# A change to a kernel

A Trainium2 kernel in raw Bass. Each change is traced through the code before it is run; then its result is given, and at the end why.

## The inputs

From the reference program:

~~~python
kernel_name = 'mk_seq_preln_d2_jaxref_r8_a732f0'
~~~

The reference program's inputs, by name, type and shape:

~~~text
L0_attn_resid_pre: float32 [2, 512, 256]
L0_attn_W_Q: float32 [16, 256, 128]
L0_attn_W_K: float32 [16, 256, 128]
L0_attn_W_V: float32 [16, 256, 128]
L0_attn_W_O: float32 [16, 128, 256]
L0_attn_b_Q: float32 [16, 128]
L0_attn_b_K: float32 [16, 128]
L0_attn_b_V: float32 [16, 128]
L0_attn_b_O: float32 [256]
L0_ffn_gate_weight: float32 [16, 256]
L0_ffn_expert_bias: float32 [16]
L0_ffn_gate_proj: float32 [16, 128, 256]
L0_ffn_up_proj: float32 [16, 128, 256]
L0_ffn_down_proj: float32 [16, 256, 128]
L0_ffn_shared_gate: float32 [128, 256]
L0_ffn_shared_up: float32 [128, 256]
L0_ffn_shared_down: float32 [256, 128]
L1_attn_q_w: float32 [256, 256]
L1_attn_k_w: float32 [256, 256]
L1_attn_v_w: float32 [256, 256]
L1_attn_q_b: float32 [256]
L1_attn_k_b: float32 [256]
L1_attn_v_b: float32 [256]
L1_attn_out_w: float32 [256, 256]
L1_attn_out_b: float32 [256]
L1_ffn_gate_w: float32 [16, 256]
L1_ffn_expert_bias: float32 [16]
L1_ffn_w_gate: float32 [16, 128, 256]
L1_ffn_w_up: float32 [16, 128, 256]
L1_ffn_w_down: float32 [16, 256, 128]
L1_ffn_sw_gate: float32 [128, 256]
L1_ffn_sw_up: float32 [128, 256]
L1_ffn_sw_down: float32 [256, 128]
~~~

## The kernel

This version passes the check below. Parts that the changes do not touch are left out, as marked.

~~~python
import itertools
from contextlib import ExitStack
import numpy as np
import concourse.bass as bass
from concourse import mybir
ALU = mybir.AluOpType
ACT = mybir.ActivationFunctionType
AX = mybir.AxisListType
F32 = mybir.dt.float32
F32R = mybir.dt.float32r
BF16 = mybir.dt.bfloat16
P = 128
B, S, D = 2, 512, 256
T = B * S
# ... lines 15 to 22 left out
E, I = 16, 128
# ... lines 24 to 43 left out
def build_program(nc, a, out):
    es = ExitStack()
    with es:
# ... lines 47 to 61 left out
        xT_hi = sb("xT_hi", [P, DC, T], F32R)
# ... lines 63 to 108 left out
        def ffn_small(r):
# ... lines 110 to 131 left out
            r.cwT = sb("cwT", [E, S])
# ... lines 133 to 173 left out
        ps = es.enter_context(nc.psum_tensor("ps", [P, 8, BANK], F32))
# ... lines 175 to 203 left out
        def ln_bank(k, h, c):
            if (k, h) in RING_T:
                return BANK_OF["xT", DC * (2 * k + h) + c]
            return {(0, 0): (4, 7), (0, 1): (0, 1), (1, 0): (5, 6), (1, 1): (0, 1), (3, 1): (2, 3)}[k, h][c]
        def ln_low(dve, k, h):
            for c in range(DC):
                g = DC * h + c
                dve.wait_ge(sem("xT_hi"), 2 * DC * k + g + 1)
                dve.tensor_tensor(xT_lo[:, c, h * S:(h + 1) * S], ps[:, ln_bank(k, h, c), :],
                                  fp(xT_hi[:, c, h * S:(h + 1) * S]), ALU.subtract).then_inc(sem("xT_lo"), 1)
# ... lines 214 to 221 left out
        def ln_pe(pe, k, halves=(0, 1)):
            if k == 0:
                pe.wait_ge(sem("ident"), 16)
            for h in halves:
                for c in range(DC):
                    pe.wait_ge(sem("xn"), k * NT + QT * (h + 1))
                    if (k, h) in RING_T:
                        bank_wait(pe, "xT", DC * (2 * k + h) + c)
# ... lines 230 to 233 left out
        def ln_act(act, k, halves=(0, 1)):
            for half in halves:
                for c in range(DC):
                    act.wait_ge(sem("xT_ps"), 2 * DC * k + DC * half + c + 1)
                    act.activation(xT_hi[:, c, half * S:(half + 1) * S], ps[:, ln_bank(k, half, c), :], ACT.Copy).then_inc(sem("xT_hi"), 1)
# ... lines 239 to 249 left out
        def a0_pe(pe, i):
            if valid(i + 2, N0):
# ... lines 252 to 254 left out
                for t in range(2):
                    wait(pe, "q_rot", of_pair(n, t))
                    for j in range(3 * DC):
                        c, (pw, px) = j // 3, PARTS[j % 3]
                        if known(i) and n == 0 and t == 0 and j % 3 != 1:
                            pe.wait_ge(sem("xT_lo" if px else "xT_hi"), c + 1)
                        last = pe.matmul(ps[:, 5 + t, :], wqk[pw][:, t, c, :], (xT_hi, xT_lo)[px][:, c, b * S:(b + 1) * S],
# ... lines 262 to 304 left out
            if valid(pair_head(i), N0):
# ... lines 306 to 310 left out
                for t2 in range(2):
                    t = 2 * odd() + t2
                    for j in range(3 * DC):
                        c, (pw, px) = j // 3, PARTS[j % 3]
                        last = pe.matmul(ps[:, 2, t2 * D:(t2 + 1) * D], (xT_hi, xT_lo)[px][:, c, b * S + t * P:b * S + (t + 1) * P],
# ... lines 316 to 587 left out
        def warm(pe, count, bank, src):
            for _ in range(count):
                pe.matmul(ps[:, bank, :], src[:, 0:P], src[:, 0:S], start=True, stop=True)
# ... lines 591 to 599 left out
        def a0_at_pe(pe, i):
            if i == -2:
# ... lines 602 to 609 left out
                warm(pe, 7, 3, ones_r)
# ... lines 611 to 613 left out
            if i == N0 - 2:
                pe.wait_ge(sem("sgn"), of_tile(N0, 1))
                logits(pe, 0, 0)
# ... lines 617 to 729 left out
        PER_LAYER = {"gw_ld": 16, "ebias_ld": 32, "gw_hi": 1, "gw_lo": 1, "score_ps": 2, "score_e": 2, "scoreT_ps": 2, "score_rd": 2, "cw": 2, "cwT_ps": 2, "cwT": 2,
# ... lines 731 to 737 left out
        def half_of(t, h):
            return t[:, h * S:(h + 1) * S]
# ... lines 740 to 764 left out
        def ffn_sp_run(sp, f):
# ... lines 766 to 771 left out
            def cw_store(h):
                wait_f(sp, f, "cwT", h + 1)
                sp.dma_start(half_of(cw_dram[f], h), small.cwT[:, :]).then_inc(sem("cw_st"), 16)
# ... lines 775 to 793 left out
        def logits(pe, f, h):
# ... lines 795 to 797 left out
            if (f, h) == (1, 0):
                bank_wait(pe, "logits", 0)
            for j in range(3 * DC):
                c, (pw, px) = j // 3, PARTS[j % 3]
                last = pe.matmul(ps[0:E, Y_BANK[f, h][0], :], small.gw[pw][:, c, :], half_of((xT_hi, xT_lo)[px][:, c, :], h),
                                 start=j == 0, stop=j == 3 * DC - 1)
            last.then_inc(sem("score_ps"), 1)
        def score_turn(pe, f, h):
            wait_f(pe, f, "score_e", h + 1)
            if (f, h) == (1, 0):
                bank_wait(pe, "scoreT", 0)
# ... lines 809 to 811 left out
        def cw_turn(pe, f, h):
# ... lines 813 to 815 left out
            if (f, h) == (1, 0):
                bank_wait(pe, "cwT", 0)
# ... lines 818 to 820 left out
        def cw_spread(pe, i):
            pe.wait_ge(sem("cwT"), 1)
# ... lines 823 to 826 left out
            pe.matmul(ps[:, SPREAD_BANK[r], :], ident[0:E, r:r + 1].broadcast_to([E, P]), small.cwT[:, :],
# ... lines 828 to 835 left out
        def gate(pe, f, i):
# ... lines 837 to 842 left out
            if (f, i) == (1, M):
                wait_f(pe, f, "cwT", 2)
            for j in range(3 * DC):
                c, (pw, px) = j // 3, PARTS[j % 3]
                last = pe.matmul(ps[:, gu_pair(f, i)[0], :], ff[f].ew[pw][:, i % EW_SLOTS, c * P:(c + 1) * P],
                                 half_of((xT_hi, xT_lo)[px][:, c, :], h), start=j == 0, stop=j == 3 * DC - 1)
            last.then_inc(sem("gate"), 1)
        def up(pe, f, i):
            m, h = ITEMS[i]
            wait_f(pe, f, "gu", gu_before(f, i))
            for j in range(3 * DC):
                c, (pw, px) = j // 3, PARTS[j % 3]
                last = pe.matmul(ps[:, gu_pair(f, i)[1], :], ff[f].ew[pw][:, i % EW_SLOTS, (DC + c) * P:(DC + c + 1) * P],
                                 half_of((xT_hi, xT_lo)[px][:, c, :], h), start=j == 0, stop=j == 3 * DC - 1)
            last.then_inc(sem("up"), 1)
        def down(pe, f, i):
            m, h = ITEMS[i]
            wait_f(pe, f, "hid_lo", i + 1)
            if m == 0:
                wait_f(pe, f, "score_rd", h + 1)
                wait_f(pe, f, "cwT", h + 1 if (f, h) != (0, 0) else 0)
# ... lines 864 to 871 left out
        def row_pe(pe, f, i):
# ... lines 873 to 889 left out
            if i == LOGIT_AT[f]:
                logits(pe, f, 1)
# ... lines 892 to 935 left out
        def cw_take(act, f, h):
            wait_f(act, f, "cwT_ps", h + 1)
            if 2 * f + h > 0:
                act.wait_ge(sem("cw_st"), 16 * (2 * f + h))
            act.activation(small.cwT[:, :], ps[0:E, CWT_BANK[f, h], :], ACT.Copy).then_inc(sem("cwT"), 1)
# ... lines 941 to 1105 left out
                        then(dve.tensor_tensor(r.pairsum[:, :, col:col + n], grp[:, :, 0:n], grp[:, :, gap:GSIZE], ALU.add))
                    prev()
                    then(dve.tensor_reduce(r.gscore[:, :, :].rearrange("p t g -> p (t g)"), r.pairsum[:, :, :], AX.X, ALU.max))
                    yield
                    prev()
                    ranked(QT, GROUPS, r.gscore[:, :, :], r.ggt[:, :, :], r.geq[:, :, :], lower4[:, :], r.grank[:, :])
                    then(dve.tensor_scalar(r.gkeep[:, :], r.grank[:, :], float(GROUP_KEEP), None, ALU.is_lt))
                    prev()
                    then(dve.tensor_scalar(r.gpen[:, :], r.gkeep[:, :], BIG, -BIG, ALU.mult, ALU.add))
                    msk = r.masked[:, :, :].rearrange("p t (g i) -> p (t g) i", i=GSIZE)
                    over = [P, QT * GROUPS, GSIZE]
                    then(dve.tensor_tensor(msk, grp, r.gkeep[:, :].unsqueeze(2).broadcast_to(over), ALU.mult))
                    prev()
                    then(dve.tensor_tensor(msk, msk, r.gpen[:, :].unsqueeze(2).broadcast_to(over), ALU.add))
                    prev()
                    value = r.masked
                yield
                for t in range(QT):
                    then(dve.max(out=r.best[:, t, :], in_=value[:, t, :]))
                prev()
                least = r.best[:, :, TOPK - 1:TOPK].broadcast_to([P, QT, E])
                then(dve.tensor_tensor(r.above[:, :, :], value[:, :, :], least, ALU.is_gt))
                then(dve.tensor_tensor(runs[0][:, :, E:], value[:, :, :], least, ALU.is_equal))
                prev()
                then(dve.tensor_reduce(r.nabove[:, :], r.above[:, :, :], AX.X, ALU.add))
                for k in range(4):
                    gap = 1 << k
                    then(dve.tensor_tensor(runs[k + 1][:, :, E:], runs[k][:, :, E:], runs[k][:, :, E - gap:2 * E - gap], ALU.add))
                    prev()
                yield
                then(dve.tensor_tensor(r.fits[:, :, :], runs[4][:, :, E:], r.nabove[:, :].unsqueeze(2).broadcast_to([P, QT, E]), ALU.add))
                prev()
                then(dve.scalar_tensor_tensor(out=r.fits[:, :, :], in0=r.fits[:, :, :], scalar=float(TOPK), in1=runs[0][:, :, E:],
                                              op0=ALU.is_le, op1=ALU.mult))
                prev()
                then(dve.tensor_tensor(r.chosen[:, :, :], r.above[:, :, :], r.fits[:, :, :], ALU.add))
                prev()
                then(dve.tensor_tensor(r.chosen[:, :, :], r.chosen[:, :, :], score, ALU.mult))
                prev()
                then(dve.tensor_reduce(r.wsum[:, :], r.chosen[:, :, :], AX.X, ALU.add))
                prev()
                then(dve.tensor_scalar(r.wsume[:, :], r.wsum[:, :], RENORM_EPS[f], None, ALU.add))
                prev()
                then(dve.reciprocal(r.wrec[:, :], r.wsume[:, :]))
                prev()
                dve.scalar_tensor_tensor(out=r.cw[:, h, :, :], in0=r.chosen[:, :, :], scalar=ROUTE_SCALE[f],
                                         in1=r.wrec[:, :].unsqueeze(2).broadcast_to([P, QT, E]),
                                         op0=ALU.mult, op1=ALU.mult).then_inc(sem("cw"), 1)
                yield
        GROUPS1 = [(t, mt, h) for h in range(2) for mt in range(DC) for t in range(2)]
        QUADS = N1 // 2
        HEADS = 4
        TILES = QUADS * HEADS * QT
        STEPS = QUADS * QT
        SLOTS = 6
        LEAD = 7
        WARM_MAX = range(26, 32)
        LOW_DVE = 4
        S_BANKS = 3
        S_BANK = (3, 0, 1)
        PV_BANK = 2
        TAKEN_AT, ZT_AT, ZC_AT = 1, 1, 2
        ZT_TAIL, ZC_TAIL = 2, 3
        ROW_STATS, ROW_T = 19, 20
        ROW_GROUP = {21: ((0, 0), (0, 1)), 22: ((1, 0), (1, 1)), 23: ((2, 0), (2, 1)), 24: ((3, 0),), 25: ((3, 1),)}
        ROW_V = {25: 0, 26: 1}
        ROW_HIGH = {22: 0, 23: 1, 24: 2, 26: 3}
        ROW_LEAD = {27: -7, 28: -6, 29: -5, 30: -4, 31: -3, 32: -2, NI: -1}
        ROW_STACK = {23: 0, 24: 1, 26: 2, 27: 3}
        ROW_LOADS = {25: (0, 4), 29: (4, SLOTS)}
        ROW_BO, ROW_ONE = 27, 8
        STEP_T1 = 3
        STEP_GROUP = {(4, 1): (4, 0), (4, 3): (4, 1), (5, 1): (5, 0), (5, 3): (5, 1), (7, 2): (6, 0), (8, 2): (6, 1),
                      (9, 3): (7, 0), (10, 3): (7, 1)}
        STEP_HIGH = {5: 4, 6: 5, 9: 6, 11: 7}
        STEP_V = {(12, 2): 2, (13, 2): 3}
        STEP_BO = 6
        STEP_Y = {19: (0, 1), 20: (2, 3)}
        STEP_LN, STEP_T0, STEP_LOGIT = 21, 24, 25
        STEP_SPLIT = {21: 0, 22: 1, 23: 2, 27: 3, 28: 4}
# ... lines 1186 to 1191 stand in the diff
        def head_rows(quad, j, count):
            pair = 2 * quad + j // 2
            return pair % SLOTS, slice(j % 2 * STK, j % 2 * STK + count)
        def has_tile(k):
            return k + LEAD < TILES // HEADS
        def taken_at(k, j):
            return (k + 3) // QT if j == TAKEN_AT and (k + 3) % QT == 0 and 0 <= k + 3 < STEPS else None
        def zT_at(k, j):
            return k // QT - 1 if j == ZT_AT and k % QT == 1 and k > QT else None
        def zc_at(k, j):
            return k // QT // 2 - 1 if j == ZC_AT and k % QT == 2 and k > QT and k // QT % 2 == 0 else None
        ROW_RING = (2, 3, 4, 7)
        STEP_RING = (4, 5, 6, 7)
        LATE_BANK = {("zT", 5): 4, ("zc", 2): 7, ("zT", 6): 7, ("logits", 0): 4, ("scoreT", 0): 7, ("cwT", 0): 7}
        def bank_order():
            order = []
            def step(k, j):
                if has_tile(k):
                    order.append(("max", HEADS * (k + LEAD) + j))
                if taken_at(k, j) is not None:
                    order.append(("taken", taken_at(k, j)))
                if zT_at(k, j) is not None:
                    order.append(("zT", zT_at(k, j)))
                if zc_at(k, j) is not None:
                    order.append(("zc", zc_at(k, j)))
                if (k, j) in STEP_GROUP:
                    order.append(("qk", 2 * STEP_GROUP[k, j][0] + STEP_GROUP[k, j][1]))
                if (k, j) in STEP_V:
                    order.append(("v", STEP_V[k, j]))
            for i in range(ROW_T, NI + 1):
                for j in range(2):
                    if i in ROW_LEAD:
                        step(ROW_LEAD[i], j)
                if i == ROW_T:
                    order.extend(("xT", 2 * DC * 2 + c) for c in range(DC))
                order.extend(("qk", 2 * g + sw) for g, sw in ROW_GROUP.get(i, ()))
                if i in ROW_V:
                    order.append(("v", ROW_V[i]))
                for j in range(2, HEADS):
                    if i in ROW_LEAD:
                        step(ROW_LEAD[i], j)
            rows = len(order)
            for k in range(STEPS):
                for j in range(HEADS):
                    step(k, j)
                order.extend(("y", t) for t in STEP_Y.get(k, ()))
                if k == STEP_T1:
                    order.extend(("xT", 2 * DC * 2 + DC + c) for c in range(DC))
                if k == STEP_T0:
                    order.extend(("xT", 2 * DC * 3 + c) for c in range(DC))
                if k == STEP_LOGIT:
                    order.append(("logits", 0))
                    order.append(("scoreT", 0))
                if k == STEP_CWT:
                    order.append(("cwT", 0))
            banks, n = {}, 0
            for place, entry in enumerate(order):
                if entry in LATE_BANK:
                    banks[entry] = LATE_BANK[entry]
                    continue
                if place == rows:
                    n = 0
                banks[entry] = (ROW_RING if place < rows else STEP_RING)[n % 4]
                n += 1
            return order, banks
        ORDER, BANK_OF = bank_order()
        DONE_BY = {"max": "max", "taken": "nmT", "zT": "znT", "zc": "zc", "qk": "rs", "v": "v1", "y": "y_add", "xT": "xT_lo",
                   "logits": "score_e", "scoreT": "score_rd", "cwT": "cwT"}
        def bank_wait(eng, kind, n):
            place = ORDER.index((kind, n))
            same = [entry for entry in ORDER[:place] if BANK_OF[entry] == BANK_OF[kind, n]]
            if same:
                kind, n = same[-1]
                eng.wait_ge(sem(DONE_BY[kind]), n + 1 + (2 if kind in ("logits", "scoreT", "cwT") else 0))
        ONES_AT = {4: (0, 0), 5: (0, 1), 6: (1, 0), 7: (1, 1)}
        W1_LOAD_AT = {7 + part: part for part in range(6)}
        TAB1_AT = 14
        W1_AT = {11 + 2 * part: part for part in range(5)}
        def stack(sp, g):
            t, mt, h = GROUPS1[g]
# ... lines 1272 to 1313 left out
        def loads_after(sp, quad):
            sp.wait_ge(sem("st_ps"), HEADS * QT * (quad + 1))
# ... lines 1316 to 1337 left out
        def group_pe(pe, g, sw):
            t, mt, h = GROUPS1[g]
            bank_wait(pe, "qk", 2 * g + sw)
# ... lines 1341 to 1345 left out
            for j in range(3 * DC):
                ch, (pw, px) = j // 3, PARTS[j % 3]
                last = pe.matmul(ps[:, BANK_OF["qk", 2 * g + sw], :], w1[pw][:, 2 * t + sw, ch, mt * P:(mt + 1) * P],
                                 half_of((xT_hi, xT_lo)[px][:, ch, :], h), start=j == 0, stop=j == 3 * DC - 1)
            last.then_inc(sem("qk1_ps"), 1)
        def v_pe(pe, v):
            bank_wait(pe, "v", v)
            pe.wait_ge(sem("w1_lo"), 5)
            for t2 in range(2):
                t = 2 * v + t2
                for j in range(3 * DC):
                    ch, (pw, px) = j // 3, PARTS[j % 3]
                    last = pe.matmul(ps[:, BANK_OF["v", v], t2 * D:(t2 + 1) * D], (xT_hi, xT_lo)[px][:, ch, t * P:(t + 1) * P],
                                     w1[pw][:, 4, ch, :], start=j == 0, stop=j == 3 * DC - 1)
            last.then_inc(sem("v1_ps"), 1)
        def maximum_pe(pe, n):
# ... lines 1362 to 1365 left out
            bank_wait(pe, "max", n)
            if n in WARM_MAX:
                warm(pe, 2, BANK_OF["max", n], xT_hi[:, 0, :])
            pe.matmul(ps[:, BANK_OF["max", n], :], qs[rows, slot, qi * P:(qi + 1) * P], ks[rows, slot, :],
                      start=True, stop=True).then_inc(sem("s1"), 1)
        def taken_pe(pe, quad):
            pe.wait_ge(sem("nm_lo"), quad + 1)
            bank_wait(pe, "taken", quad)
            pe.transpose(ps[0:2 * HEADS * QT, BANK_OF["taken", quad], 0:P], fp(nm_s[:, quad % 2, :]), ident[:, :]
                         ).then_inc(sem("nmT_ps"), 1)
        def zT_pe(pe, quad):
            pe.wait_ge(sem("zst"), quad + 1)
            if quad < QUADS - 1:
                bank_wait(pe, "zT", quad)
            bank = BANK_OF["zT", quad] if quad < QUADS - 1 else ZT_TAIL
            for i in range(QT):
                last = pe.transpose(ps[:, bank, i * P:(i + 1) * P], zst[:, quad % 2, i * P:(i + 1) * P], ident[:, :])
            last.then_inc(sem("zT"), 1)
        def zc_pe(pe, ch):
            pe.wait_ge(sem("znT"), 2 * ch + 2)
            if ch < B * DC - 1:
                bank_wait(pe, "zc", ch)
            bank = BANK_OF["zc", ch] if ch < B * DC - 1 else ZC_TAIL
            for i in range(QT):
                last = pe.transpose(ps[:, bank, i * P:(i + 1) * P], znT[:, i, :, :].rearrange("p a b -> p (a b)"), ident[:, :])
            last.then_inc(sem("zcT"), 1)
        def slot_pe(pe, k, j):
            if has_tile(k):
                maximum_pe(pe, HEADS * (k + LEAD) + j)
            if taken_at(k, j) is not None:
                taken_pe(pe, taken_at(k, j))
            if zT_at(k, j) is not None:
                zT_pe(pe, zT_at(k, j))
            if zc_at(k, j) is not None:
                zc_pe(pe, zc_at(k, j))
            if (k, j) in STEP_GROUP:
                group_pe(pe, *STEP_GROUP[k, j])
            if (k, j) in STEP_V:
                v_pe(pe, STEP_V[k, j])
        def a1_row_pe(pe, i, part):
            if part == 1:
                for g, sw in ROW_GROUP.get(i, ()):
                    group_pe(pe, g, sw)
                if i in ROW_V:
                    v_pe(pe, ROW_V[i])
            if i in ROW_LEAD:
                for j in (0, 1) if part == 0 else (2, 3):
                    slot_pe(pe, ROW_LEAD[i], j)
        def y_pe(pe, t, bank, col):
            for ch in range(DC):
                last = pe.matmul(ps[:, bank, col:col + D], zc[:, t // QT * DC + ch, t % QT * P:(t % QT + 1) * P], w1_raw[:, 5, ch, :],
                                 start=ch == 0 and col == 0, stop=ch == DC - 1, skip_group_check=True)
            last.then_inc(sem("y1"), 1)
        def pv_pe(pe, s, j):
            quad, kt = divmod(s, QT)
            if s == 0 and j == 0:
                pe.wait_ge(sem("max"), HEADS * LEAD)
            if kt == 0 and j == 0:
                pe.wait_ge(sem("vx_one"), quad // QT + 1)
                wait(pe, "zst", quad)
                pe.wait_ge(sem("v1"), quad // QT * 2 + 2)
            pe.wait_ge(sem("e1"), HEADS * s + j + 1)
            pe.matmul(ps[2 * DH1 * j:2 * DH1 * (j + 1), PV_BANK, :], vx[quad // QT][:, kt, HEADS * (quad % QT) + j, :],
                      e1[:, s % 2 * HEADS + j, :], start=kt == 0, stop=kt == QT - 1, skip_group_check=True).then_inc(sem("pv1"), 1)
        def a1_last_pv(pe):
            for j in range(HEADS):
                pv_pe(pe, STEPS - 1, j)
        def a1_tail_pe(pe, i):
            if i == TAIL_ZT:
                pe.wait_ge(sem("e1"), HEADS * STEPS)
                zT_pe(pe, QUADS - 1)
            if i == TAIL_ZC:
                zc_pe(pe, B * DC - 1)
            if i == TAIL_Y:
                pe.wait_ge(sem("zc"), B * DC)
                for t in range(QT):
                    y_pe(pe, QT + t, t // 2, t % 2 * D)
        def a1_pe(pe):
            def scores(n):
                s, j = divmod(n, HEADS)
                quad, kt = divmod(s, QT)
                slot_at, rows = head_rows(quad, j, ROWS_M)
                if kt == 0 and j == 0:
                    pe.wait_ge(sem(f"nm_st{quad % 2}"), 64 * (quad // 2 + 1))
                if n == 0:
                    pe.wait_ge(sem("max"), HEADS * (LEAD - 1) + 1)
                elif n < S_BANKS:
                    pe.wait_ge(sem("x_add"), 6 + n)
                wait(pe, "e1", n - S_BANKS + 1)
                pe.matmul(ps[:, S_BANK[n % S_BANKS], :], ks[rows, slot_at, kt * P:(kt + 1) * P], qs[rows, slot_at, :],
                          start=True, stop=True).then_inc(sem("st_ps"), 1)
            for n in range(S_BANKS):
                scores(n)
            for s in range(STEPS):
                if s > 0:
                    for j in range(HEADS):
# ... lines 1462 to 1467 stand in the diff
                    if (s, j) == (STEP_LOGIT, 2):
                        logits(pe, 1, 0)
                    if (s, j) == (STEP_LOGIT + 1, 0):
                        score_turn(pe, 1, 0)
                    if item is not None and j == 0:
                        gate(pe, 1, item)
                    if item is not None and j == 2:
                        up(pe, 1, item)
                for n, t in enumerate(STEP_Y.get(s, ())):
                    if t == 0:
                        pe.wait_ge(sem("zc"), DC)
                        pe.wait_ge(sem("w1_ld2"), 32)
                    bank_wait(pe, "y", t)
                    y_pe(pe, t, BANK_OF["y", t], 0)
                if s == STEP_T1:
                    ln_pe(pe, 2, (1,))
                if s == STEP_T0:
                    ln_pe(pe, 3, (0,))
                if s == STEP_CWT:
                    cw_turn(pe, 1, 0)
                if item in (3, 4):
                    down(pe, 1, item - 3)
        def high(act, g):
            t, mt, h = GROUPS1[g]
            act.wait_ge(sem("rr"), g + 1)
            if g == 4:
                act.wait_ge(sem("stk_st"), 16 * 3 * 4)
            act.activation(qk1[0][:, t, mt, :], rr[:, g % 2, :], ACT.Copy).then_inc(sem("qk1_hi"), 1)
        def take(act, quad):
            act.wait_ge(sem("nmT_ps"), quad + 1)
            wait(act, f"nm_st{quad % 2}", 64 * (quad // 2))
            act.activation(nmT[:, quad % 2, :], ps[0:2 * HEADS * QT, BANK_OF["taken", quad], 0:P], ACT.Copy).then_inc(sem("nmT"), 1)
        def chunk(act, ch):
            act.wait_ge(sem("zcT"), ch + 1)
            act.activation(zc[:, ch, :], ps[:, BANK_OF["zc", ch] if ch < B * DC - 1 else ZC_TAIL, :], ACT.Copy).then_inc(sem("zc"), 1)
        def read_out(act, quad):
            act.wait_ge(sem("pv1"), HEADS * QT * (quad + 1))
            wait(act, "zT", quad - 1)
            act.activation(zst[:, quad % 2, :], ps[:, PV_BANK, :], ACT.Copy).then_inc(sem("zst"), 1)
        def w1_high(act, part):
            act.wait_ge(sem(f"w1_ld{part // 2}"), 32)
            act.activation(w1[0][:, part, :, :], w1_raw[:, part, :, :], ACT.Copy).then_inc(sem("w1_hi"), 1)
        def w1_low(dve, part):
            dve.wait_ge(sem("w1_hi"), part + 1)
            dve.tensor_tensor(w1[1][:, part, :, :], w1_raw[:, part, :, :], fp(w1[0][:, part, :, :]),
                              ALU.subtract).then_inc(sem("w1_lo"), 1)
        def a1_row_act(act, i):
            if i in W1_AT:
                w1_high(act, W1_AT[i])
            if i == ROW_T:
                ln_act(act, 2, (0,))
            if i in ROW_HIGH:
                high(act, ROW_HIGH[i])
            if i in ROW_LEAD and taken_at(ROW_LEAD[i], TAKEN_AT) is not None:
                take(act, taken_at(ROW_LEAD[i], TAKEN_AT))
        def a1_tail_act(act, i):
            if i == TAIL_ZC:
                chunk(act, B * DC - 1)
        def a1_act(act):
            for s in range(STEPS):
                for j in range(HEADS):
                    n = HEADS * s + j
                    act.wait_ge(sem("st_ps"), n + 1)
                    wait(act, "pv1", HEADS * (s - 2) + j + 1)
                    act.activation(e1[:, s % 2 * HEADS + j, :], ps[:, S_BANK[n % S_BANKS], :], ACT.Exp, scale=SCALE1).then_inc(sem("e1"), 1)
                    if j == 1 and s % QT == 0 and s > 0:
                        read_out(act, s // QT - 1)
                if taken_at(s, TAKEN_AT) is not None:
                    take(act, taken_at(s, TAKEN_AT))
                if zc_at(s, ZC_AT) is not None:
                    chunk(act, zc_at(s, ZC_AT))
                if s in STEP_HIGH:
                    high(act, STEP_HIGH[s])
                if s == STEP_T1:
                    ln_act(act, 2, (1,))
                if s == STEP_T0:
                    ln_act(act, 3, (0,))
                if s == STEP_LOGIT:
                    score_exp(act, 1, 0)
                if s == STEP_CWT:
# ... lines 1548 to 1608 left out
        def group_dve(dve, g, sw):
# ... lines 1610 to 1615 left out
            dve.scalar_tensor_tensor(out=dst[:, g % 2, :], in0=ps[:, BANK_OF["qk", 2 * g + sw], :],
                                     scalar=b1[:, 2 * t + sw, mt:mt + 1], in1=table[:, :],
                                     op0=ALU.add, op1=ALU.mult).then_inc(sem("rs"), 1)
        def v_dve(dve, v):
            dve.wait_ge(sem("v1_ps"), v + 1)
            dve.tensor_tensor(vx[v // 2][:, v % 2 * 2:v % 2 * 2 + 2, :, 0:DH1],
                              ps[:, BANK_OF["v", v], :].rearrange("p (t h d) -> p t h d", t=2, h=H1),
                              bv1[:, :].rearrange("p (h d) -> p h d", h=H1).unsqueeze(1).broadcast_to([P, 2, H1, DH1]),
                              ALU.add).then_inc(sem("v1"), 1)
        def maximum_dve(dve, n):
# ... lines 1626 to 1628 left out
            dve.tensor_reduce(nm1[:, quad % 2, col:col + 1], ps[:, BANK_OF["max", n], :], AX.X, ALU.max,
                              negate=True).then_inc(sem("max"), 1)
            if n % (HEADS * QT) == HEADS * QT - 1:
# ... lines 1632 to 1637 left out
        def normal(dve, quad):
            zt = ps[:, BANK_OF["zT", quad] if quad < QUADS - 1 else ZT_TAIL, :].rearrange("p (i j d) -> p i j d", i=QT, j=HEADS)
# ... lines 1640 to 1643 left out
            dve.tensor_tensor(znT[:, :, quad % 2, :].rearrange("p i (j d) -> p i j d", j=HEADS), zt[:, :, :, 0:DH1],
                              rd[:, :, :].unsqueeze(3).broadcast_to([P, QT, HEADS, DH1]), ALU.mult).then_inc(sem("znT"), 1)
        def slot_dve(dve, k, j):
            if has_tile(k):
                maximum_dve(dve, HEADS * (k + LEAD) + j)
# ... lines 1649 to 1681 left out
        def a1_dve(dve):
# ... lines 1683 to 1690 left out
            for s in range(STEPS):
                for j in range(HEADS):
# ... lines 1693 to 1697 left out
                for t in STEP_Y.get(s, ()):
                    if t == 0:
                        dve.wait_ge(sem("x_bo"), 1)
                    y_add(t, BANK_OF["y", t])
# ... lines 1702 to 1706 left out
                if STEP_LOGIT < s <= STEP_LOGIT + 2:
# ... lines 1708 to 1716 left out
                if s == STEP_LOGIT + 2:
# ... lines 1718 to 1743 left out
        def _(pe):
            pe.wait_ge(sem("ones"), 1)
            warm(pe, 14, 7, ones_r)
            pe.wait_ge(sem("ln_rstd"), 1)
            warm(pe, 5, 7, ones_r)
# ... lines 1749 to 1820 left out
def kernel(**inputs):
# ... lines 1822 to 1825 left out
    aps = {k[3:]: nc.dram_tensor(k, v.shape, mybir.dt.from_np(v.dtype), kind="ExternalInput").ap() for k, v in arrays.items()}
    out = nc.dram_tensor("out", (T, D), F32, kind="ExternalOutput").ap()
# ... lines 1828 to 1830 left out
~~~

## The check

Each version is built for the chip and then run in the instruction-level simulator with its race detector on. The run must end, and the outputs must be finite and agree with the reference within bounds. A version can fail by a data race, a semaphore race, a deadlock, NaN or inf, wrong values, a read of memory that it has not written, or a refusal by the build. The simulator fills memory that was never written with NaN and refuses most reads of bytes that still belong to an earlier tile. The race detector takes semaphore waits and drains, with what follows from them, as order. Queue order serves between TensorE's matmuls and transposes, except in the row-tile case below; on another engine it does not order a compute instruction's write after an earlier compute instruction's read, whatever the distance. It also counts as data races, when nothing orders them, two engines on one PSUM bank and 32-partition quadrant, reads included; two matmuls from different row tiles of one tiling mode into one bank and quadrant; and two Pool instructions in which different Q7 cores both read or both write the same 16 partitions, the cores being counted from each operand's start partition. A wait on an engine's compute instruction covers its earlier compute instructions. Most reads of SBUF or PSUM bytes last written under another tensor's name are refused, padding included.

## Change 1, to the kernel above

~~~diff
--- before.py
+++ after.py
@@ -1186,6 +1186,9 @@
         STEP_ITEM = {26: 0, 27: 1, 29: 2, 30: 3, 31: 4}
         STEP_CWT = 28
         TAIL_ZT, TAIL_ZC, TAIL_Y = 5, 6, 7
+        STEP_WARM = {(s, 3): ("max", HEADS * (s + LEAD) + 3) for s in (21, 22, 23, 24)}
+        STEP_WARM |= {(STEP_LOGIT, 1): ("taken", 7), (STEP_LOGIT, 2): ("logits", 0), (STEP_CWT, 2): ("cwT", 0),
+                      (STEP_CWT + 1, 0): ("logits", 0)}
         def tile_at(n):
             quad, r = divmod(n, HEADS * QT)
             return quad, r // 8 * 2 + r % 2, r % 8 // 2
@@ -1462,6 +1465,10 @@
                         pv_pe(pe, s - 1, j)
                 item = STEP_ITEM.get(s)
                 for j in range(HEADS):
+                    if (s, j) in STEP_WARM:
+                        kind, n = STEP_WARM[s, j]
+                        bank_wait(pe, kind, n)
+                        warm(pe, 1 if kind == "max" else 3, BANK_OF[kind, n], half_of(xT_hi[:, 1, :], 1))
                     if HEADS * s + j + S_BANKS < HEADS * STEPS:
                         scores(HEADS * s + j + S_BANKS)
                     slot_pe(pe, s, j)
~~~

### Trace

1. Hunk 1 adds `STEP_WARM`: (21..24, 3) map to ("max", 4(s+7)+3); (25,1) to ("taken",7); (25,2) and (29,0) to ("logits",0); (28,2) to ("cwT",0). Hunk 2 adds, at the head of `a1_pe`'s j loop, a `bank_wait` and one or three `warm` matmuls into `BANK_OF[kind, n]`, reading chunk 1, half 1 of `xT_hi`. No semaphore is incremented.

2. Do the keys exist? The table `("zT", 6)` with the tail taking quad QUADS-1, and `B * DC` = 4 chunks, give QUADS = 8, STEPS = 32, TILES = 128. `has_tile(24)` holds (31 < 32), so the max keys are 115, 119, 123, 127, each issued at its own (s,3). `taken_at(25, 1)` = 28//4 = 7. Logits, taken and cwT all appear in ORDER. `STEP_LOGIT`, `LEAD` and `STEP_CWT` are assigned above the new lines. The local `n` does not disturb `scores(n)`, which has its own parameter.

3. Source bytes: `half_of(xT_hi[:, 1, :], 1)` is columns 512..1023; warm takes 128 of them as stationary and 512 as moving, both F32R, a [128,512] output of exactly one bank. Who wrote them? `ln_act(act, 2, (1,))` at step 3. PE itself consumed that half in groups 4..7 from (4,1) and in v 2, 3; the waits of `group_pe` are among omitted lines, but the h=1 groups need the same bytes.

4. Could ACT overwrite them while warm reads? At step 24 `ln_act(act, 3, (0,))` writes columns 0..511 only: disjoint. The (3,1) half uses banks 2 and 3, which PV and scores hold through the loop, and ACT waits for `xT_ps` from transposes issued after every warm. That wait covers the earlier PE reads.

5. Max keys. At (21,3), PE waits for the last ORDER entry in the bank of max 115, the same wait `maximum_pe` repeats. Between warm and the real matmul lies only `scores`, into `S_BANK` 3, 0, 1; the rings at this stage are 4..7. DVE reads the bank only after `s1`, incremented by the real matmul. Middle and last, 119 and 127, follow the same path. Is the full-array warm followed by a narrower row tile a collision? It is a different tiling mode, not two row tiles of one mode, and the Trainium skill says matmuls start and complete in program order.

6. (25,1): ring entries before taken 7 are xT 13, xT 12, max 127, max 126. Four back is max 126, so the wait is max >= 127. The banks ACT and DVE still read for xT 12 and 13 differ. zT 5, bank 4, is issued after the warm in the same slot. Taken's output rows and columns are then overwritten by the transpose before `take` reads them.

7. (25,2): bank 4, last entry zT 5, already issued at (25,1); wait is znT >= 6. Can moving that wait ahead of scores(105) close a cycle? znT 6 needs zst 6, hence pv1 96, issued by the j loop at step 24. None needs score 105. Logits then begins with start=True.

8. (28,2): bank 7 order is scoreT 0, zc 2 at (26,2), cwT 0, zT 6 at (29,1). The wait is zc >= 3, given by ACT's chunk 2 at s=26, which needs scores only to 107. zT 6 has not been written and cwT not yet, so no live result is lost.

9. (29,0): the reused key waits only for znT 6, although logits itself has since filled bank 4. Is `score_exp` possibly still reading? `score_turn` at (26,0) contains `wait_f(pe, f, "score_e", h + 1)`, and DONE_BY names score_e as the logits reader's mark. PE is therefore already behind that read. The next printed holder is unclear: `down(pe, 1, 0)` starts at step 30, after the warm, so a Y accumulation is not broken.

10. Could items 0 and 1 (`gate`, `up` at steps 26, 27) live in bank 4 or 7? `gu_pair` is omitted. Bank 4 is Y_BANK[1,0][0] for logits and LATE_BANK places zc, zT, cwT in 7 during those steps, which points to gate and up in 5 and 6. That is indication, not proof.

11. Accumulation bits: start=True clears the bits of the whole bank on the quadrants its output touches, by the Trainium skill's PSUM page. The open group through these steps is PV in bank 2; y at steps 19 and 20 is closed and its bank is entered by bank_wait.

12. The riskiest access is the (29,0) write to bank 4, closed by PE's earlier score_e wait. The remaining doubt is the unseen gu_pair. The forecast is a pass.

Verdict before the run: it passes the check (chance of passing: 85 in 100).

### Result

The version passed the check.

## Why change 1 passed

A near version failed with a data race:

~~~text
PsumBankConflict: PSUM bank conflict (core 0): Activation READ(ps) and the earlier PE WRITE(ps) both use PSUM bank 7, partitions 0-31, and nothing orders them: the earlier instruction is PE instruction #3302 and engine Activation is only synchronized with PE instructions through #3295.
Prior Instruction I-5367 :  PE Matmult out=[dt.float32@ps_set+3584:[[4096, 128], [1, 512]]] in=[dt.float32r@xT_hi_52_set+1536:[[2048, 128], [1, 512]], dt.float32r@xT_hi_52_set+1536:[[2048, 128], [1, 128]]] start_tensor_calc=True stop_tensor_calc=True tile_size=(128, 128) tile_position=(0, 0) 
[cut]
~~~

From that version to this one:

~~~diff
--- before.py
+++ after.py
@@ -1189,5 +1189,5 @@
         STEP_WARM = {(s, 3): ("max", HEADS * (s + LEAD) + 3) for s in (21, 22, 23, 24)}
         STEP_WARM |= {(STEP_LOGIT, 1): ("taken", 7), (STEP_LOGIT, 2): ("logits", 0), (STEP_CWT, 2): ("cwT", 0),
-                      (STEP_CWT + 1, 0): ("cwT", 0)}
+                      (STEP_CWT + 1, 0): ("logits", 0)}
         def tile_at(n):
             quad, r = divmod(n, HEADS * QT)
~~~

The easiest place to break was the warm at `(STEP_CWT + 1, 0)`. `bank_wait` for an entry finds only earlier ORDER entries in its bank, so reusing a key does not wait for that entry's own reader.

With key ("logits", 0) the warm goes to bank 4 and `bank_wait` asks for `znT` >= 6, from zT 5. The logits have since filled the bank. Their read was already passed at (26, 0), where `score_turn` runs `wait_f(pe, f, "score_e", h + 1)`.

The near version used ("cwT", 0), which is bank 7. Its `bank_wait` asks only for `zc` >= 3. At the end of step 28 `cw_turn(pe, 1, 0)` fills the bank, and `cw_take` reads `ps[0:E, CWT_BANK[f, h], :]` on ACT, with no printed PE wait for that read before (29, 0).

The message fits: Activation READ, bank 7, partitions 0-31, and a PE write at offset 3584 = 7 × 512 from `xT_hi` offset 1536 = 1024 + 512. The reader is likely `cw_take`; the printed part of the message does not name the reading instruction. The rule is the message's, and the PSUM page of the Trainium skill describes the same collision per bank and quadrant. At (28, 2) the same cwT key is safe, because `cw_turn` has not yet run.

On a chip. No chip run of this version is shown, and a pass in the simulator leaves that open.

The trace in hindsight. The forecast was right. Step 9 decided it: it saw that the reused key waits only for `znT` 6 although logits had refilled bank 4, and closed that with the `score_e` wait in `score_turn`. Step 8 gave the matching fact for bank 7 at (28, 2), zc >= 3.

Step 10 rested on the left-out `gu_pair` and said so; step 4 rested on left-out lines for when half (3, 1) is transposed. The pass settles that no gate or up read conflicts with these warms in the simulator. It does not settle which banks `gu_pair` returns.

To carry over. When filler matmuls reuse a bank-order key, check that the engine has also waited for the reader of that key's own entry if the entry has already been issued; a wait on the bank's previous holder does not cover it.
